# Split of the Vector engine's combined second-layernorm statistics and expert routing step into two separate steps per turn

A Trainium2 kernel in raw Bass, reviewed for correctness before it was run.

## The reference

~~~python
import numpy as np
import jax
import jax.numpy as jnp
def _softmax(x, axis=-1):
    return jax.nn.softmax(x, axis=axis)
def _gelu(x):
    return jax.nn.gelu(x, approximate=True)
def _silu(x):
    return jax.nn.silu(x)
def _sigmoid(x):
    return jax.nn.sigmoid(x)
def _layernorm(x, axis=-1, eps=1e-05):
    m = jnp.mean(x, axis=axis, keepdims=True)
    v = jnp.var(x, axis=axis, keepdims=True)
    return (x - m) / jnp.sqrt(v + eps)
def _scatter_add(tgt, idx, src, axis=0):
    return tgt.at[idx].add(src)
def _segment_sum(src, seg, n):
    return jax.ops.segment_sum(src, seg, n)
kernel_name = 'mk_adj_ffn_d1_adj_r2_e8e964'
def setup_inputs(seed: int=0):
    np.random.seed(seed)
    _w = jnp.asarray
    def _rec_inputs():
        import jax
        import jax.numpy as jnp
        _gk = jax.random.key(seed)
        x = -0.0002928 + 1 * jax.random.normal(jax.random.fold_in(_gk, 1), (32, 256, 128), jnp.float32)
        _a = jax.random.bernoulli(jax.random.fold_in(_gk, 2), 0.0625, (32, 256, 256))
        _af = _a.astype(jnp.float32)
        adj = _af
        _nm = jnp.ones((32, 256), dtype=bool)
        nodemask = jnp.where(_nm, 1.0, 0.0).astype(jnp.float32)
        return (x, adj, nodemask)
    x, adj, nodemask = _rec_inputs()
    def _L0_gnn_setup():
        import jax, jax.numpy as jnp
        import numpy as np
        B, N, IN_DIM, OUT_DIM = (8, 1024, 128, 128)
        EDGE_P = 0.02
        MASK_P = 0.9
        key = jax.random.key(seed)
        ks = jax.random.split(key, 8)
        x = jax.random.normal(ks[0], (B, N, IN_DIM), dtype=jnp.float32)
        adj = (jax.random.uniform(ks[1], (B, N, N)) < EDGE_P).astype(jnp.float32)
        mask = (jax.random.uniform(ks[2], (B, N)) < MASK_P).astype(jnp.float32)
        lim1 = 1.0 / np.sqrt(IN_DIM)
        W = jax.random.uniform(ks[3], (OUT_DIM, IN_DIM), minval=-lim1, maxval=lim1, dtype=jnp.float32)
        b = jax.random.uniform(ks[4], (OUT_DIM,), minval=-lim1, maxval=lim1, dtype=jnp.float32)
        lim2 = 1.0 / np.sqrt(2 * OUT_DIM)
        a1 = jax.random.uniform(ks[5], (OUT_DIM,), minval=-lim2, maxval=lim2, dtype=jnp.float32)
        a2 = jax.random.uniform(ks[6], (OUT_DIM,), minval=-lim2, maxval=lim2, dtype=jnp.float32)
        att_b = jax.random.uniform(ks[7], (), minval=-lim2, maxval=lim2, dtype=jnp.float32)
        return {'x': x, 'adj': adj, 'mask': mask, 'W': W, 'b': b, 'a1': a1, 'a2': a2, 'att_b': att_b}
    _L0_gnn_all = _L0_gnn_setup()
    _L0_gnn_in = {k: v for k, v in _L0_gnn_all.items() if k in ('W', 'b', 'a1', 'a2', 'att_b')}
    del _L0_gnn_all
    def _L0_ffn_setup():
        import jax, jax.numpy as jnp
        import numpy as np
        B, S, H, F, E, K = (8, 2048, 128, 256, 16, 2)
        EPS = 1e-05
        key = jax.random.key(seed)
        ks = jax.random.split(key, 9)
        sc = 0.02
        return {'x': jax.random.normal(ks[0], (B, S, H), dtype=jnp.float32), 'gate_w': jax.random.normal(ks[1], (H, E), dtype=jnp.float32) * sc, 'gate_b': jnp.zeros((E,), dtype=jnp.float32), 'w1': jax.random.normal(ks[2], (E, H, F), dtype=jnp.float32) * sc, 'b1': jnp.zeros((E, F), dtype=jnp.float32), 'w2': jax.random.normal(ks[3], (E, F, H), dtype=jnp.float32) * sc, 'b2': jnp.zeros((E, H), dtype=jnp.float32), 'gamma': jnp.ones((H,), dtype=jnp.float32), 'beta': jnp.zeros((H,), dtype=jnp.float32)}
    _L0_ffn_all = _L0_ffn_setup()
    _L0_ffn_in = {k: v for k, v in _L0_ffn_all.items() if k in ('gate_w', 'gate_b', 'w1', 'b1', 'w2', 'b2', 'gamma', 'beta')}
    del _L0_ffn_all
    return {'x': x, 'adj': adj, 'nodemask': nodemask, 'L0_gnn_W': _L0_gnn_in['W'], 'L0_gnn_b': _L0_gnn_in['b'], 'L0_gnn_a1': _L0_gnn_in['a1'], 'L0_gnn_a2': _L0_gnn_in['a2'], 'L0_gnn_att_b': _L0_gnn_in['att_b'], 'L0_ffn_gate_w': _L0_ffn_in['gate_w'], 'L0_ffn_gate_b': _L0_ffn_in['gate_b'], 'L0_ffn_w1': _L0_ffn_in['w1'], 'L0_ffn_b1': _L0_ffn_in['b1'], 'L0_ffn_w2': _L0_ffn_in['w2'], 'L0_ffn_b2': _L0_ffn_in['b2'], 'L0_ffn_gamma': _L0_ffn_in['gamma'], 'L0_ffn_beta': _L0_ffn_in['beta']}
def reference(x, adj, nodemask, L0_gnn_W, L0_gnn_b, L0_gnn_a1, L0_gnn_a2, L0_gnn_att_b, L0_ffn_gate_w, L0_ffn_gate_b, L0_ffn_w1, L0_ffn_b1, L0_ffn_w2, L0_ffn_b2, L0_ffn_gamma, L0_ffn_beta):
    import jax
    import jax.numpy as jnp
    def _L0_gnn_ref(x, adj, mask, W, b, a1, a2, att_b):
        import jax, jax.numpy as jnp
        import numpy as np
        B, N, IN_DIM, OUT_DIM = (8, 1024, 128, 128)
        EDGE_P = 0.02
        MASK_P = 0.9
        h = jnp.einsum('bni,di->bnd', x, W) + b
        s1 = h @ a1
        s2 = h @ a2
        logits = s1[:, :, None] + s2[:, None, :] + att_b
        att = jax.nn.sigmoid(logits) * adj
        att = att * mask[:, :, None] * mask[:, None, :]
        att = att / (jnp.sum(att, axis=-1, keepdims=True) + 1e-08)
        h_new = jnp.einsum('bij,bjd->bid', att, h)
        return h_new * mask[:, :, None]
    def _L0_ffn_ref(x, gate_w, gate_b, w1, b1, w2, b2, gamma, beta):
        import jax, jax.numpy as jnp
        import numpy as np
        B, S, H, F, E, K = (8, 2048, 128, 256, 16, 2)
        EPS = 1e-05
        gate_logits = x @ gate_w + gate_b
        topk_vals, topk_idx = jax.lax.top_k(gate_logits, K)
        topk_w = jax.nn.softmax(topk_vals, axis=-1)
        h = jax.nn.relu(jnp.einsum('bsh,ehf->bsef', x, w1) + b1)
        expert_out = jnp.einsum('bsef,efh->bseh', h, w2) + b2
        sel = jnp.take_along_axis(expert_out, topk_idx[:, :, :, None], axis=2)
        moe = jnp.sum(topk_w[..., None] * sel, axis=2)
        y = x + moe
        mu = jnp.mean(y, axis=-1, keepdims=True)
        var = jnp.var(y, axis=-1, keepdims=True)
        return (y - mu) / jnp.sqrt(var + EPS) * gamma + beta
    x = x + _L0_gnn_ref(_layernorm(x, axis=-1), adj, nodemask, L0_gnn_W, L0_gnn_b, L0_gnn_a1, L0_gnn_a2, L0_gnn_att_b)
    x = x + _L0_ffn_ref(_layernorm(x, axis=-1), L0_ffn_gate_w, L0_ffn_gate_b, L0_ffn_w1, L0_ffn_b1, L0_ffn_w2, L0_ffn_b2, L0_ffn_gamma, L0_ffn_beta)
    return x
_drawn_inputs = setup_inputs
def setup_inputs(seed=0):
    import zlib
    import numpy as np
    out = dict(_drawn_inputs(seed))
    spreads = {'L0_ffn_gate_b': (0.0, 0.1),
     'L0_ffn_b1': (0.0, 0.8),
     'L0_ffn_b2': (0.0, 0.1),
     'L0_ffn_gamma': (1.0, 0.2),
     'L0_ffn_beta': (0.0, 0.1)}
    factors = {'L0_gnn_a1': 8.0, 'L0_ffn_w1': 3.647, 'L0_ffn_w2': 2.863}
    for name, (base, spread) in spreads.items():
        noise = np.random.default_rng([zlib.crc32(name.encode()), seed]).standard_normal(out[name].shape)
        drawn = base * np.exp(spread * noise) if base else spread * noise
        out[name] = jnp.asarray(drawn.astype(out[name].dtype))
    for name, factor in factors.items():
        out[name] = (out[name] * factor).astype(out[name].dtype)
    return out
~~~

## The kernel before

This version passed the check below.

Parts that the change does not touch are left out, as marked.

~~~python
from contextlib import ExitStack
import concourse.bass as bass
from concourse import mybir
F32 = mybir.dt.float32
BF16 = mybir.dt.bfloat16
I32 = mybir.dt.int32
U32 = mybir.dt.uint32
ALU = mybir.AluOpType
ACT = mybir.ActivationFunctionType
AX = mybir.AxisListType.X
P = 128
D = 128
GRAPHS, NODES = 32, 256
TPG = NODES // P
PAIRS = GRAPHS // 2
TPP = 2 * TPG
TILES = GRAPHS * TPG
TOKENS = GRAPHS * NODES
XCHUNKS = ((0, 4), (4, 16), (16, 32), (32, 48), (48, 64))
TPX = max(hi - lo for lo, hi in XCHUNKS)
EXPERTS, HID, TOPK = 16, 256, 2
FC = HID // P
BT = 256
TPB = BT // P
IN_RING = 8
RING = 4
NBLK = -(-(TOKENS * TOPK // BT + EXPERTS) // IN_RING) * IN_RING
BTURNS = NBLK // IN_RING
CAP = TOKENS + BT
PAD_ROW = EXPERTS * CAP
TO, WEIGHT, FIRST = D, D + 1, D + 2
RW = D + 3
B1, B2 = HID + FC * D, HID + FC * D + FC
WCOLS = B2 + D
HA = D + 2
GT = 4
GROUPS = TILES // GT
CRING = 4
CTURNS = GROUPS // CRING
DVE_FROM = 3
LOOP_FROM, LOOP_TO = 4, PAIRS - 2
SCATTERS = TPP * TOPK
EPS = 1e-5
def begun(turn, ago=1):
    return not isinstance(turn, int) or turn >= ago
def valid(pair):
    return not isinstance(pair, int) or 0 <= pair < PAIRS
def build(nc, x, adj, nodemask, gnn_w, gnn_b, gnn_a1, gnn_a2, att_b, gate_w, gate_b, experts, gamma, beta, out):
    ctx = ExitStack()
    with ctx:
        def sb(name, shape, dt=F32):
            return ctx.enter_context(nc.sbuf_tensor(name, shape, dt))
        def sem(name):
            return ctx.enter_context(nc.semaphore(name))
        sorted_x = nc.dram_tensor("sorted_x", (PAD_ROW + BT, RW), F32, kind="Internal").ap()
        token_y = nc.dram_tensor("token_y", (TOKENS * TOPK, D), F32, kind="Internal").ap()
# ... lines 57 to 131 left out
        psum = ctx.enter_context(nc.psum_tensor("psum", [P, 8, 512], F32))
# ... lines 133 to 175 left out
        def _(sp):
# ... lines 177 to 198 left out
            for e in range(0, EXPERTS, 2):
                row = sp.value_load(fill_row[0:1, e:e + 1], min_val=0, max_val=PAD_ROW - BT)
                sp.dma_start(sorted_x[bass.ds(row, BT), :].rearrange("(p t) c -> p t c", t=TPB),
                             pad_rows[:, :, :]).then_inc(filled, 16)
            sp.wait_ge(table_done, 1)
            def load_block(k, q):
                b = k * IN_RING + q
                entry = sp.value_load(tab[0:1, bass.ds(b, 1)], min_val=0, max_val=PAD_ROW * EXPERTS + EXPERTS - 1)
                e = (entry & (EXPERTS - 1)).with_bounds(min_val=0, max_val=EXPERTS - 1)
                row = (entry >> (EXPERTS.bit_length() - 1)).with_bounds(min_val=0, max_val=PAD_ROW)
                if begun(k):
                    sp.wait_ge(yb_done, b - IN_RING + 1)
                    sp.sem_inc(sp_passed, 1)
                sp.dma_start(wb[:, q, :], experts[bass.ds(e, 1), :, :].rearrange("a p c -> p (a c)")
                             ).then_inc(block_in[q], 16)
                if not begun(k) and q == 0:
                    sp.wait_ge(filled, 16 * (EXPERTS + 1))
                    sp.wait_ge(scattered[0], 16 * SCATTERS * PAIRS // 2)
                    sp.wait_ge(scattered[1], 16 * SCATTERS * PAIRS // 2)
                sp.dma_start(xb[:, q, :, :], sorted_x[bass.ds(row, BT), :].rearrange("(p t) c -> p t c", t=TPB)
                             ).then_inc(block_in[q], 16)
            for q in range(IN_RING):
# ... lines 221 to 226 left out
            def load_group(k, q):
                g = k * CRING + q
                if begun(k):
                    sp.wait_ge(added, g - CRING + 1)
                sp.dma_start(got[:, q, :, :, :], token_v[:, bass.ds(g * GT, GT), :, :]).then_inc(got_in[q], 16)
            for q in range(CRING):
                load_group(0, q)
# ... lines 234 to 239 left out
        def _(pool):
# ... lines 241 to 246 left out
            g.memset(neg_half[:, :], -0.5).then_inc(const_done, 1)
            g.memset(eps_t[:, :], EPS).then_inc(const_done, 1)
            for k in range(TOPK):
                g.memset(xrow[:, :, k, :, FIRST], 1.0 - k).then_inc(const_done, 1)
            pool.wait_ge(pool_step, 3)
# ... lines 252 to 255 left out
            for dst, pattern, base, by_partition in (
                    (iota_e[:, :], [[1, EXPERTS]], 0, 0), (iota_p[:, :], [[0, 1]], 0, 1),
                    (first_row[:, :], [[CAP, EXPERTS]], 0, 0), (result_row[:, :, :], [[1, TOPK], [2 * P, TILES]], 0, 2),
                    (pad_rows[:, :, TO], [[2, TPB]], 2 * TOKENS, 2 * TPB)):
                g.iota(dst, pattern=pattern, base=base, channel_multiplier=by_partition,
                       allow_small_or_imprecise_dtypes=True).then_inc(const_done, 1)
            def rstd1_of(c):
                lo, hi = XCHUNKS[c]
                pool.wait_ge(stats1, c + 1)
                g.tensor_scalar(rs1[:, lo:hi], mv1[:, lo:hi, 1], EPS, None, ALU.add).then_inc(pool_step, 1)
                g.tensor_scalar(shift1[:, 0, lo:hi], mv1[:, lo:hi, 0], -1.0, None, ALU.mult).then_inc(pool_step, 1)
                pool.wait_ge(pool_step, 3 + 3 * c + 2)
                g.tensor_tensor(rstd1[:, lo:hi], rs1[:, lo:hi], neg_half[:, 0:hi - lo], ALU.pow).then_inc(pool_step, 1)
                pool.wait_ge(pool_step, 3 + 3 * c + 3)
                g.tensor_tensor(shift1[:, 1, lo:hi], shift1[:, 0, lo:hi], rstd1[:, lo:hi], ALU.mult
                                ).then_inc(rstd1_done, (hi - lo) // TPP)
            def rstd2(i):
                pool.wait_ge(stats2, i + 1)
                g.tensor_tensor(rs2[:, 1, :], rs2[:, 0, :], neg_half[:, 0:TPP], ALU.pow).then_inc(pool_step, 1)
                pool.wait_ge(pool_step, 3 + 3 * len(XCHUNKS) + i + 1)
                g.tensor_tensor(rs2[:, 3, :], rs2[:, 2, :], rs2[:, 1, :], ALU.mult).then_inc(rstd2_done, 1)
            def scatter(slot, tiles):
                for t in tiles:
                    for k in range(TOPK):
                        pool.indirect_dma_start(
                            sorted_x, bass.IndirectOffsetOnAxis(ap=rows[:, slot, t, k:k + 1], axis=0),
                            xrow[:, slot, k, t, :], None).then_inc(scattered[slot], 16)
            def turn(m, slot):
                if valid(m - 3):
                    pool.wait_ge(xrow_done, m - 2)
                    pool.wait_ge(rows_done, m - 2)
                    pool.sem_inc(pool_passed, 1)
                    scatter(slot, range(TPP - 1))
                if valid(m - 1):
                    rstd2(m - 1)
                if valid(m - 3):
                    scatter(slot, range(TPP - 1, TPP))
            for c in range(len(XCHUNKS)):
# ... lines 294 to 301 left out
            with pool.Fori(0, NBLK // RING) as k:
                for q in range(RING):
                    pool.wait_ge(yb_done, k * RING + q + 1)
                    pool.sem_inc(pool_passed, 1)
                    for t in range(TPB):
                        pool.indirect_dma_start(
                            token_y, bass.IndirectOffsetOnAxis(ap=y_row[:, q, t:t + 1], axis=0), yb[:, q, t, :], None,
                            bounds_check=TOKENS * TOPK - 1, oob_is_err=False).then_inc(yb_out[q], 16)
            def finish(k, q):
                i = k * CRING + q
                pool.wait_ge(z_done, i + 1)
                g.tensor_tensor(z[:, q, :, :], z[:, q, :, :], gamma_bc[:, None, :].broadcast_to([P, GT, D]), ALU.mult
                                ).then_inc(scaled, 1)
                if begun(k):
                    pool.wait_ge(res_out[q], 16 * k)
                pool.wait_ge(scaled, i + 1)
                g.tensor_tensor(res[:, q, 0:DVE_FROM, :], z[:, q, 0:DVE_FROM, :], xmid[:, bass.ds(i * GT, DVE_FROM), :],
                                ALU.add).then_inc(res_done, 1)
            for q in range(CRING):
                finish(0, q)
# ... lines 322 to 325 left out
        def _(act):
            for c, (lo, hi) in enumerate(XCHUNKS):
                if c == 1:
                    act.wait_ge(weights_in, 16 * 6)
                act.dma_start(xmid[:, lo:hi, :], x_v[:, lo:hi, :]).then_inc(x_in[c], 16)
            def norm1(i):
                act.wait_ge(rstd1_done, i + 1)
                if begun(i):
                    act.wait_ge(xT_done, i)
                for t in range(TPP):
                    tile = bass.ds(i * TPP + t, 1)
                    last = act.activation(xn[:, t, :], xmid[:, tile, :].rearrange("p a c -> p (a c)"), ACT.Identity,
                                          bias=shift1[:, 1, tile], scale=rstd1[:, tile])
                last.then_inc(xn_done, 1)
            def transposed2(i):
                act.wait_ge(x2T_done, i + 1)
                if begun(i):
                    act.wait_ge(gate_done, i)
                act.copy(xn2T[:, :], xT_ps).then_inc(x2T_copied, 1)
            def keep(i, slot):
                if begun(i, 2):
                    act.wait_ge(scattered[slot], free_after(i, slot))
                act.copy(xrow[:, slot, :, :, TO], result_row[:, :, bass.ds(i * TPP, TPP)])
                act.copy(xrow[:, slot, :, :, 0:D], xn2[:, None, :, :].broadcast_to([P, TOPK, TPP, D])).then_inc(x_kept, 1)
            def weigh(i, slot):
                act.wait_ge(chosen_done, i + 1)
                for k in range(TOPK):
                    last = act.activation(xrow[:, slot, k, :, WEIGHT], lead[:, :], ACT.Sigmoid, scale=1.0 - 2.0 * k)
                last.then_inc(xrow_done, 1)
            def transposed(i):
                act.wait_ge(xT_done, i + 1)
                if begun(i):
                    act.wait_ge(h_g, 2 * i)
                act.copy(xnT[:, :], xT_ps).then_inc(xT_copied, 1)
            def keep_h(i, p, slot):
                act.wait_ge(h_g, 2 * i + p + 1)
                if begun(i, 2):
                    act.wait_ge(agg_g, 2 * i + p - 3)
                act.copy(h_sb[:, slot, p, :, :], h_v).then_inc(h_sb_g, 1)
            def sigmoids(i, slot):
                act.wait_ge(s1_done, i + 1)
                for p in range(2):
                    act.wait_ge(h_sb_g, 2 * i + p + 1)
                    if begun(i):
                        act.wait_ge(att_g, 2 * i + p - 1)
                    for t in range(TPG):
# ... lines 372 to 374 left out
            def norm2(i):
                act.wait_ge(rstd2_done, i + 1)
                if begun(i):
                    act.wait_ge(x2T_done, i)
                    act.wait_ge(x_kept, i)
                for t in range(TPP):
                    last = act.activation(xn2[:, t, :], xmid[:, bass.ds(i * TPP + t, 1), :].rearrange("p a c -> p (a c)"),
                                          ACT.Identity, bias=rs2[:, 3, t:t + 1], scale=rs2[:, 1, t:t + 1])
                last.then_inc(xn2_done, 1)
            def turn(m, slot):
                if valid(m - 2):
                    transposed2(m - 2)
                if valid(m + 1):
                    keep_h(m + 1, 0, 1 - slot)
                if valid(m + 2):
                    norm1(m + 2)
                if valid(m + 1):
                    keep_h(m + 1, 1, 1 - slot)
                    sigmoids(m + 1, 1 - slot)
                if valid(m - 2):
                    keep(m - 2, slot)
                if valid(m + 2):
                    transposed(m + 2)
                if valid(m - 2):
                    weigh(m - 2, slot)
                if valid(m - 1):
                    norm2(m - 1)
            act.wait_ge(const_done, 13)
# ... lines 403 to 412 left out
            for e in range(1, EXPERTS, 2):
                row = act.value_load(fill_row[0:1, e:e + 1], min_val=0, max_val=PAD_ROW - BT)
                act.dma_start(sorted_x[bass.ds(row, BT), :].rearrange("(p t) c -> p t c", t=TPB),
                              pad_rows[:, :, :]).then_inc(filled, 16)
            def relu(k, q):
                b = k * IN_RING + q
                act.wait_ge(l1_done, b + 1)
                if begun(k) or q >= RING:
                    act.wait_ge(l2_done, b - RING + 1)
                for c in range(FC):
                    last = act.activation(hid[:, q % RING, c, :], psum[:, 2 + q % 2, c * BT:(c + 1) * BT], ACT.Relu,
                                          bias=wb[:, q, B1 + c:B1 + c + 1])
                last.then_inc(hid_done, 1)
                if begun(k) or q >= RING:
                    act.wait_ge(yb_done, b - RING + 1)
                for t in range(TPB):
# ... lines 429 to 439 left out
            def normalise(k, q):
                g = k * CRING + q
                act.wait_ge(shift_done, g + 1)
                if begun(k):
                    act.wait_ge(res_done, g - CRING + 1)
                    act.wait_ge(dve_added, g - CRING + 1)
# ... lines 446 to 449 left out
            def store_group(k, q):
                g = k * CRING + q
                act.wait_ge(res_done, g + 1)
                act.wait_ge(dve_added, g + 1)
                act.dma_start(out_v[:, bass.ds(g * GT, GT), :], res[:, q, :, :]).then_inc(res_out[q], 16)
            for q in range(CRING):
                deviation(0, q)
                normalise(0, q)
            store_group(0, 0)
            with act.Fori(1, CTURNS) as k:
                for q in range(CRING):
                    deviation(k, q)
                    normalise(k, q)
                    if q < CRING - 1:
                        store_group(k - 1, q + 1)
                    else:
                        store_group(k, 0)
            for q in range(1, CRING):
                store_group(CTURNS - 1, q)
        @block.vector
        def _(dve):
# ... lines 471 to 476 left out
            def setup():
                dve.wait_ge(weights_in, 16 * 6)
                v.tensor_copy(a1_bc[:, :], vec[:, 0:1].broadcast_to([P, P])).then_inc(setup_dve, 1)
                v.tensor_tensor(vec[:, 3:4], vec[:, 0:1], vec[:, 1:2], ALU.add).then_inc(setup_dve, 1)
                v.memset(h_bias[:, D:D + 1], 1.0).then_inc(setup_dve, 1)
                v.memset(w_aug[:, D:D + 1], 0.0).then_inc(setup_dve, 1)
# ... lines 483 to 488 left out
                v.tensor_copy(u1_bc[:, :], psum[:, 0, 2 * P:3 * P]).then_inc(setup_dve, 1)
                v.tensor_tensor(h_bias[:, D + 1:D + 2], psum[0:1, 0, P + 1:P + 2], att_b_sb[:, :], ALU.add
                                ).then_inc(setup_dve, 1)
                dve.wait_ge(dve_step, n)
                step(v.tensor_tensor(mask_sq[:, :], mask_t[:, :], mask_t[:, :], ALU.mult))
            def stats_of(c):
                lo, hi = XCHUNKS[c]
# ... lines 496 to 498 left out
                for t in range(lo, hi):
                    n = step(v.bn_stats(st1[:, t - lo, :], xmid[:, t, :]))
                dve.wait_ge(dve_step, n)
                for t in range(lo, hi):
                    last = v.bn_aggr(mv1[:, t, :], st1[:, t - lo, :])
                last.then_inc(stats1, 1)
            def attend(i, p, t):
                if t == 0:
                    dve.wait_ge(adjT_g, 2 * i + p + 1)
                    dve.wait_ge(sig_g, 2 * i + p + 1)
                    if begun(i):
                        dve.wait_ge(agg_g, 2 * i + p - 1)
                last = v.scalar_tensor_tensor(
                    out=att[:, p, t, :], in0=adjT_ps[:, p, t * NODES:(t + 1) * NODES],
                    scalar=mask_t[:, bass.ds((2 * i + p) * TPG + t, 1)], in1=sig[:, p, t, :], op0=ALU.mult, op1=ALU.mult)
                if t == TPG - 1:
                    last.then_inc(att_g, 1)
            def by_graph(cols, i):
                return cols[:, bass.ds(i * TPP, TPP)].rearrange("p (g t) -> p g t", t=TPG)
            def attention_and_residual(m):
                i, res, now = m - 1, valid(m - 1), valid(m)
                if res:
                    dve.wait_ge(agg_g, 2 * i + 2)
                    n = step(v.tensor_tensor(den[:, 0, :, :], agg_v[:, :, :, D], by_graph(mask_t, i), ALU.mult))
                if now:
                    attend(m, 0, 0)
                if res:
                    dve.wait_ge(dve_step, n)
                    n = step(v.tensor_scalar(den[:, 1, :, :], den[:, 0, :, :], 1e-8, None, ALU.add))
                if now:
                    attend(m, 0, 1)
                if res:
                    dve.wait_ge(dve_step, n)
                    n = step(v.reciprocal(den[:, 2, :, :], den[:, 1, :, :]))
                if now:
                    attend(m, 1, 0)
                if res:
                    dve.wait_ge(dve_step, n)
                    n = step(v.tensor_tensor(den[:, 3, :, :], den[:, 2, :, :], by_graph(mask_sq, i), ALU.mult))
                if now:
                    attend(m, 1, 1)
                if res:
                    dve.wait_ge(dve_step, n)
                    for t in range(TPP):
                        row = xmid[:, bass.ds(i * TPP + t, 1), :].rearrange("p a c -> p (a c)")
                        ins = v.scalar_tensor_tensor(out=row, in0=agg_v[:, t // TPG, t % TPG, 0:D],
                                                     scalar=den[:, 3, t // TPG, t % TPG:t % TPG + 1],
                                                     in1=row, op0=ALU.mult, op1=ALU.add)
                    ins.then_inc(xmid_done, 1)
            def variance_and_route(m):
                i, var, now = m - 1, valid(m - 1), valid(m - 2)
                if var:
                    dve.wait_ge(xmid_done, i + 1)
                    dve.sem_inc(dve_passed, 1)
                    for t in range(TPP):
                        n = step(v.bn_stats(st2[:, t, :], xmid[:, bass.ds(i * TPP + t, 1), :].rearrange("p a c -> p (a c)")))
                if now:
                    dve.wait_ge(gate_done, m - 1)
                    n = step(v.tensor_tensor(logits[:, :, :], gate_v, gate_b_bc[:, None, :].broadcast_to([P, TPP, EXPERTS]),
                                             ALU.add))
                if now:
                    dve.wait_ge(dve_step, n)
                    dve.sem_inc(dve_passed, 1)
                    for t in range(TPP):
                        n = step(v.max(m8[:, t, :], logits[:, t, :]))
                if var:
                    dve.wait_ge(dve_step, n - TPP if now else n)
                    dve.sem_inc(dve_passed, 1)
                    for t in range(TPP):
                        n = step(v.bn_aggr(mv2[:, t, :], st2[:, t, :]))
                if now:
                    dve.wait_ge(dve_step, n - TPP if var else n)
                    dve.sem_inc(dve_passed, 1)
                    for t in range(TPP):
                        n = step(v.max_index(i8[:, t, :], m8[:, t, :], logits[:, t, :]))
                    if begun(m - 2):
                        dve.wait_ge(xrow_done, m - 2)
                    v.tensor_tensor(lead[:, :], m8[:, :, 0], m8[:, :, 1], ALU.subtract)
                if var:
                    dve.wait_ge(dve_step, n - TPP if now else n)
                    v.tensor_scalar(rs2[:, 2, :], mv2[:, :, 0], -1.0, None, ALU.mult)
                    v.tensor_scalar(rs2[:, 0, :], mv2[:, :, 1], EPS, None, ALU.add).then_inc(stats2, 1)
                if now:
                    dve.wait_ge(dve_step, n)
                    n = step(v.tensor_tensor(
                        onehot[:, :, :, :],
                        i8[:, :, 0:TOPK].rearrange("p t (k a) -> p t k a", a=1).broadcast_to([P, TPP, TOPK, EXPERTS]),
                        iota_e[:, None, None, :].broadcast_to([P, TPP, TOPK, EXPERTS]), ALU.is_equal))
                    dve.wait_ge(dve_step, n)
                    v.tensor_tensor(chosen[:, :, :], onehot[:, :, 0, :], onehot[:, :, 1, :], ALU.add).then_inc(chosen_done, 1)
            def place(i, slot):
                dve.wait_ge(rank_done, i + 1)
                n = step(v.tensor_tensor(row_of[:, :, :], rank_v, count[:, None, :].broadcast_to([P, TPP, EXPERTS]), ALU.add))
                dve.wait_ge(dve_step, n)
                step(v.tensor_tensor(count[:, :], count[:, :], total_v, ALU.add))
                n = step(v.tensor_tensor(picked[:, :, :, :], onehot[:, :, :, :],
                                         row_of[:, :, None, :].broadcast_to([P, TPP, TOPK, EXPERTS]), ALU.mult))
                if begun(i, 2):
                    dve.wait_ge(scattered[slot], free_after(i, slot))
                dve.wait_ge(dve_step, n)
                with nc.allow_low_precision(reason="whole numbers below 2**24 are summed in float32, then stored as int32"):
                    v.tensor_reduce(rows[:, slot, :, :], picked[:, :, :, :], axis=AX, op=ALU.add).then_inc(rows_done, 1)
            def turn(m, slot):
                attention_and_residual(m)
                variance_and_route(m)
                if valid(m - 2):
                    place(m - 2, slot)
            stats_of(0)
            setup()
            for c in range(1, len(XCHUNKS) - 1):
                stats_of(c)
            turn(0, 0)
            stats_of(len(XCHUNKS) - 1)
            turn(1, 1)
            per = steps[0]
            turn(2, 0)
            per = steps[0] - per
            turn(3, 1)
            base = steps[0]
            with dve.Fori(0, (LOOP_TO - LOOP_FROM) // 2) as j:
                for s in range(2):
                    steps[0] = base + j * (2 * per) + s * per
                    turn(LOOP_FROM + 2 * j + s, (LOOP_FROM + s) % 2)
            steps[0] = base + per * (LOOP_TO - LOOP_FROM)
            for m in range(LOOP_TO, PAIRS + 2):
                turn(m, m % 2)
            dve.wait_ge(dve_step, steps[0])
            v.tensor_copy(fill_row[:, :], count[:, :]).then_inc(fill_done, 1)
            n = step(v.scalar_tensor_tensor(out=past[:, 0, :], in0=count[:, :], scalar=float(BT - 1), in1=first_row[:, :],
                                            op0=ALU.add, op1=ALU.subtract))
            dve.wait_ge(dve_step, n)
            n = step(v.tensor_copy(cnt_i[:, 0, :], past[:, 0, :]))
            dve.wait_ge(dve_step, n)
            n = step(v.tensor_scalar(cnt_i[:, 1, :], cnt_i[:, 0, :], BT.bit_length() - 1, None, ALU.arith_shift_right))
            dve.wait_ge(dve_step, n)
            n = step(v.tensor_copy(nblk[:, :], cnt_i[:, 1, :]))
            dve.wait_ge(dve_step, n)
            n = step(v.tensor_tensor_scan(last_blk[:, :], ones_f[:, 0:EXPERTS], nblk[:, :], 0.0, ALU.mult, ALU.add))
            dve.wait_ge(dve_step, n)
            n = step(v.tensor_scalar(past[:, 0, :], last_blk[:, :], iota_p[:, :], None, ALU.is_le))
            dve.wait_ge(dve_step, n)
            step(v.tensor_reduce(blk[:, 0:1], past[:, 0, :], axis=AX, op=ALU.add))
            n = step(v.tensor_tensor(past[:, 1, :], past[:, 0, :], nblk[:, :], ALU.mult))
            dve.wait_ge(dve_step, n)
            n = step(v.tensor_reduce(blk[:, 1:2], past[:, 1, :], axis=AX, op=ALU.add))
            dve.wait_ge(dve_step, n)
            step(v.tensor_scalar(blk[:, 3:4], blk[:, 0:1], float(EXPERTS - 1), None, ALU.min))
            step(v.tensor_scalar(blk[:, 4:5], blk[:, 0:1], float(EXPERTS), None, ALU.is_lt))
            n = step(v.tensor_tensor(blk[:, 2:3], iota_p[:, :], blk[:, 1:2], ALU.subtract))
            dve.wait_ge(dve_step, n)
            n = step(v.scalar_tensor_tensor(out=blk[:, 5:6], in0=blk[:, 2:3], scalar=float(BT), in1=blk[:, 4:5],
                                            op0=ALU.mult, op1=ALU.mult))
            dve.wait_ge(dve_step, n)
            n = step(v.scalar_tensor_tensor(out=blk[:, 6:7], in0=blk[:, 0:1], scalar=float(CAP), in1=blk[:, 5:6],
                                            op0=ALU.mult, op1=ALU.add))
            dve.wait_ge(dve_step, n)
            v.scalar_tensor_tensor(out=blk[:, 7:8], in0=blk[:, 6:7], scalar=float(EXPERTS), in1=blk[:, 3:4],
                                   op0=ALU.mult, op1=ALU.add).then_inc(table_cols, 1)
            dve.wait_ge(table_ps, 1)
            v.tensor_copy(tab[:, :], psum[0:1, 0, 0:P]).then_inc(table_done, 1)
            def block_x(k, q):
                b, h = k * IN_RING + q, q % RING
                dve.wait_ge(xbT_ps_done, b + 1)
                if begun(k) or q >= RING:
                    dve.wait_ge(l1_done, b - RING + 1)
                v.tensor_copy(xbT[:, h, :], psum[:, q % 2, 0:BT]).then_inc(xbT_done, 1)
            def block_y(b, q, earlier):
                h = q % RING
                if begun(earlier):
                    dve.wait_ge(yb_out[h], 16 * TPB * earlier)
                dve.wait_ge(l2_done, b + 1)
                n = step(v.tensor_tensor(
                    yb[:, h, :, :], psum[:, 4 + q % 2, 0:TPB * D].rearrange("p (t c) -> p t c", c=D),
                    wb[:, q, None, B2:B2 + D].broadcast_to([P, TPB, D]), ALU.add))
                v.tensor_copy(y_row[:, h, :], xb[:, q, :, TO])
                dve.wait_ge(first_done, b + 1)
                dve.wait_ge(dve_step, n)
                for t in range(TPB):
                    last = v.scalar_tensor_tensor(out=yb[:, h, t, :], in0=yb[:, h, t, :],
                                                  scalar=xb[:, q, t, WEIGHT:WEIGHT + 1],
                                                  in1=x_first[:, h, t, :], op0=ALU.mult, op1=ALU.add)
                last.then_inc(yb_done, 1)
            def add_beta(k):
                tiles = xmid[:, bass.ds(k * GT, GT), :]
                v.tensor_tensor(tiles, tiles, beta_bc[:, None, :].broadcast_to([P, GT, D]), ALU.add)
            base = steps[0]
            def turn_b(k, q):
# ... lines 686 to 702 left out
            for b in (NBLK - 2, NBLK - 1):
                block_y(b, b % IN_RING, b // RING)
            def add(k, q):
                dve.wait_ge(got_in[q], 16 * (k + 1))
                if begun(k):
                    dve.wait_ge(z_done, k * CRING + q - CRING + 1)
                v.tensor_tensor(y[:, q, :, :], got[:, q, :, 0, :], got[:, q, :, 1, :], ALU.add).then_inc(added, 1)
            def aggregate(q):
                for t in range(GT):
                    last = v.bn_aggr(mv3[:, q, t, :], st3[:, q, t, :])
                last.then_inc(y_done, 1)
            def stats(k, q):
                dve.wait_ge(added, k * CRING + q + 1)
                dve.sem_inc(dve_passed, 1)
                for t in range(GT):
                    step(v.bn_stats(st3[:, q, t, :], y[:, q, t, :]))
            def shift(g, q):
                dve.wait_ge(std_done, g + 1)
                n = step(v.reciprocal(rs3[:, q, 1, :], rs3[:, q, 0, :]))
                dve.wait_ge(dve_step, n)
                v.scalar_tensor_tensor(out=rs3[:, q, 2, :], in0=mv3[:, q, :, 0], scalar=-1.0, in1=rs3[:, q, 1, :],
                                       op0=ALU.mult, op1=ALU.mult).then_inc(shift_done, 1)
            def finish(k, q):
                g = k * CRING + q
                dve.wait_ge(scaled, g + 1)
                if begun(k):
                    dve.wait_ge(res_out[q], 16 * k)
                v.tensor_tensor(res[:, q, DVE_FROM:GT, :], z[:, q, DVE_FROM:GT, :],
                                xmid[:, bass.ds(g * GT + DVE_FROM, GT - DVE_FROM), :], ALU.add).then_inc(dve_added, 1)
            def turn_c(k, q):
                last_q = (q - 1) % CRING
                n = steps[0]
                add(k, q)
                dve.wait_ge(dve_step, n)
                dve.sem_inc(dve_passed, 1)
                aggregate(last_q)
                stats(k, q)
                shift(k * CRING + q - 1, last_q)
            add(0, 0)
            stats(0, 0)
            for q in range(1, CRING):
# ... lines 744 to 746 left out
            with dve.Fori(1, CTURNS) as k:
                for q in range(CRING):
                    steps[0] = base + ((k - 1) * CRING + q) * per
                    turn_c(k, q)
                    if q < CRING - 1:
                        finish(k - 1, q + 1)
                    else:
                        finish(k, 0)
            dve.wait_ge(dve_step, base + (GROUPS - CRING) * per)
# ... lines 756 to 761 left out
        def _(pe):
# ... lines 763 to 772 left out
            def transpose_x(i):
                pe.wait_ge(xn_done, i + 1)
                if begun(i, 4):
                    pe.wait_ge(x2T_copied, i - 3)
                for t in range(TPP):
                    last = tr(xT_ps[:, t * P:(t + 1) * P], xn[:, t, :], ident[:, :])
                last.then_inc(xT_done, 1)
            def transpose_adj(i):
                for p in range(2):
                    pe.wait_ge(adj_in_s[p], 16 * (i + 1))
                    if begun(i):
                        pe.wait_ge(att_g, 2 * i + p - 1)
                    for jt in range(TPG):
# ... lines 786 to 789 left out
            def project(i):
                pe.wait_ge(xT_copied, i + 1)
                for p in range(2):
                    if begun(i) or p:
                        pe.wait_ge(h_sb_g, 2 * i + p)
                    for t in range(TPG):
# ... lines 796 to 798 left out
                    if p == 0:
                        last.then_inc(h_g, 1)
                        if begun(i):
                            pe.wait_ge(sig_g, 2 * i)
                        mm(s1_ps, u1_bc[:, :], xnT[:, :], start=True, stop=True).then_inc(s1_done, 1)
                last.then_inc(h_g, 1)
            def aggregate(i, slot):
                if begun(i):
                    pe.wait_ge(xmid_done, i)
                for p in range(2):
                    pe.wait_ge(h_sb_g, 2 * i + p + 1)
# ... lines 810 to 821 left out
            def gate(i):
                if not begun(i):
                    pe.wait_ge(late_in, 16 * 4)
                pe.wait_ge(x2T_copied, i + 1)
                if begun(i):
                    pe.wait_ge(rows_done, i)
                for t in range(TPP):
                    last = mm(gate_v[:, t, :], xn2T[:, t * P:(t + 1) * P], gate_w_sb[:, :], start=True, stop=True)
                last.then_inc(gate_done, 1)
            def rank(i):
                pe.wait_ge(chosen_done, i + 1)
                for t in range(TPP):
                    for s in range(t):
                        mm(rank_v[:, t, :], ones[:, :], chosen[:, s, :], start=(s == 0), stop=False)
                    mm(rank_v[:, t, :], before[:, :], chosen[:, t, :], start=(t == 0), stop=True)
                for t in range(TPP):
                    last = mm(total_v, ones[:, :], chosen[:, t, :], start=(t == 0), stop=(t == TPP - 1))
                last.then_inc(rank_done, 1)
            def turn(m, slot):
                if valid(m - 2):
                    transpose_x2(m - 2, m + 2 if not isinstance(m, int) else min(m + 2, PAIRS))
                if valid(m + 1):
                    project(m + 1)
                if valid(m - 2):
                    gate(m - 2)
                if valid(m):
                    aggregate(m, slot)
                if valid(m - 2):
                    rank(m - 2)
                if valid(m + 2):
                    transpose_x(m + 2)
                if valid(m + 1):
                    transpose_adj(m + 1)
            transpose_x(0)
# ... lines 856 to 904 left out
def kernel(x, adj, nodemask, L0_gnn_W, L0_gnn_b, L0_gnn_a1, L0_gnn_a2, L0_gnn_att_b, L0_ffn_gate_w, L0_ffn_gate_b,
# ... lines 906 to 911 left out
    experts = np.concatenate([
        w1,
        w2.reshape(EXPERTS, FC, P, D).transpose(0, 2, 1, 3).reshape(EXPERTS, P, FC * D),
        b1.reshape(EXPERTS, FC, P).transpose(0, 2, 1),
        np.broadcast_to(b2[:, None, :], (EXPERTS, P, D)),
    ], axis=2)
    arrays = dict(
# ... lines 919 to 923 left out
    args = [nc.dram_tensor(name, a.shape, F32, kind="ExternalInput").ap() for name, a in arrays.items()]
    out = nc.dram_tensor("out_dram", (GRAPHS, NODES, D), F32, kind="ExternalOutput").ap()
# ... lines 926 to 928 left out
~~~

## The change

The interleaved `variance_and_route(m)` becomes two plain functions, `variance(i)` and `route(i)`, called one after the other in the Vector engine's `turn`. `variance(m - 1)` computes the second layernorm's mean and variance and signals `stats2` as early as it can. `route(m - 2)` then adds the gate bias, picks the top two experts and builds the one-hot matrices. The arithmetic and the number of counted steps per turn stay the same, so the loop's `dve_step` bookkeeping is untouched.

~~~diff
--- before.py
+++ after.py
@@ -544,49 +544,42 @@
                         ins = v.scalar_tensor_tensor(out=row, in0=agg_v[:, t // TPG, t % TPG, 0:D],
                                                      scalar=den[:, 3, t // TPG, t % TPG:t % TPG + 1],
                                                      in1=row, op0=ALU.mult, op1=ALU.add)
                     ins.then_inc(xmid_done, 1)
-            def variance_and_route(m):
-                i, var, now = m - 1, valid(m - 1), valid(m - 2)
-                if var:
-                    dve.wait_ge(xmid_done, i + 1)
-                    dve.sem_inc(dve_passed, 1)
-                    for t in range(TPP):
-                        n = step(v.bn_stats(st2[:, t, :], xmid[:, bass.ds(i * TPP + t, 1), :].rearrange("p a c -> p (a c)")))
-                if now:
-                    dve.wait_ge(gate_done, m - 1)
-                    n = step(v.tensor_tensor(logits[:, :, :], gate_v, gate_b_bc[:, None, :].broadcast_to([P, TPP, EXPERTS]),
-                                             ALU.add))
-                if now:
-                    dve.wait_ge(dve_step, n)
-                    dve.sem_inc(dve_passed, 1)
-                    for t in range(TPP):
-                        n = step(v.max(m8[:, t, :], logits[:, t, :]))
-                if var:
-                    dve.wait_ge(dve_step, n - TPP if now else n)
-                    dve.sem_inc(dve_passed, 1)
-                    for t in range(TPP):
-                        n = step(v.bn_aggr(mv2[:, t, :], st2[:, t, :]))
-                if now:
-                    dve.wait_ge(dve_step, n - TPP if var else n)
-                    dve.sem_inc(dve_passed, 1)
-                    for t in range(TPP):
-                        n = step(v.max_index(i8[:, t, :], m8[:, t, :], logits[:, t, :]))
-                    if begun(m - 2):
-                        dve.wait_ge(xrow_done, m - 2)
-                    v.tensor_tensor(lead[:, :], m8[:, :, 0], m8[:, :, 1], ALU.subtract)
-                if var:
-                    dve.wait_ge(dve_step, n - TPP if now else n)
-                    v.tensor_scalar(rs2[:, 2, :], mv2[:, :, 0], -1.0, None, ALU.mult)
-                    v.tensor_scalar(rs2[:, 0, :], mv2[:, :, 1], EPS, None, ALU.add).then_inc(stats2, 1)
-                if now:
-                    dve.wait_ge(dve_step, n)
-                    n = step(v.tensor_tensor(
-                        onehot[:, :, :, :],
-                        i8[:, :, 0:TOPK].rearrange("p t (k a) -> p t k a", a=1).broadcast_to([P, TPP, TOPK, EXPERTS]),
-                        iota_e[:, None, None, :].broadcast_to([P, TPP, TOPK, EXPERTS]), ALU.is_equal))
-                    dve.wait_ge(dve_step, n)
-                    v.tensor_tensor(chosen[:, :, :], onehot[:, :, 0, :], onehot[:, :, 1, :], ALU.add).then_inc(chosen_done, 1)
+            def variance(i):
+                dve.wait_ge(xmid_done, i + 1)
+                dve.sem_inc(dve_passed, 1)
+                for t in range(TPP):
+                    n = step(v.bn_stats(st2[:, t, :], xmid[:, bass.ds(i * TPP + t, 1), :].rearrange("p a c -> p (a c)")))
+                dve.wait_ge(dve_step, n)
+                dve.sem_inc(dve_passed, 1)
+                for t in range(TPP):
+                    n = step(v.bn_aggr(mv2[:, t, :], st2[:, t, :]))
+                dve.wait_ge(dve_step, n)
+                v.tensor_scalar(rs2[:, 2, :], mv2[:, :, 0], -1.0, None, ALU.mult)
+                v.tensor_scalar(rs2[:, 0, :], mv2[:, :, 1], EPS, None, ALU.add).then_inc(stats2, 1)
+            def route(i):
+                dve.wait_ge(gate_done, i + 1)
+                n = step(v.tensor_tensor(logits[:, :, :], gate_v, gate_b_bc[:, None, :].broadcast_to([P, TPP, EXPERTS]),
+                                         ALU.add))
+                dve.wait_ge(dve_step, n)
+                dve.sem_inc(dve_passed, 1)
+                for t in range(TPP):
+                    n = step(v.max(m8[:, t, :], logits[:, t, :]))
+                dve.wait_ge(dve_step, n)
+                dve.sem_inc(dve_passed, 1)
+                for t in range(TPP):
+                    n = step(v.max_index(i8[:, t, :], m8[:, t, :], logits[:, t, :]))
+                if begun(i):
+                    dve.wait_ge(xrow_done, i)
+                v.tensor_tensor(lead[:, :], m8[:, :, 0], m8[:, :, 1], ALU.subtract)
+                dve.wait_ge(dve_step, n)
+                n = step(v.tensor_tensor(
+                    onehot[:, :, :, :],
+                    i8[:, :, 0:TOPK].rearrange("p t (k a) -> p t k a", a=1).broadcast_to([P, TPP, TOPK, EXPERTS]),
+                    iota_e[:, None, None, :].broadcast_to([P, TPP, TOPK, EXPERTS]), ALU.is_equal))
+                dve.wait_ge(dve_step, n)
+                v.tensor_tensor(chosen[:, :, :], onehot[:, :, 0, :], onehot[:, :, 1, :], ALU.add).then_inc(chosen_done, 1)
             def place(i, slot):
                 dve.wait_ge(rank_done, i + 1)
                 n = step(v.tensor_tensor(row_of[:, :, :], rank_v, count[:, None, :].broadcast_to([P, TPP, EXPERTS]), ALU.add))
                 dve.wait_ge(dve_step, n)
@@ -599,9 +592,12 @@
                 with nc.allow_low_precision(reason="whole numbers below 2**24 are summed in float32, then stored as int32"):
                     v.tensor_reduce(rows[:, slot, :, :], picked[:, :, :, :], axis=AX, op=ALU.add).then_inc(rows_done, 1)
             def turn(m, slot):
                 attention_and_residual(m)
-                variance_and_route(m)
+                if valid(m - 1):
+                    variance(m - 1)
+                if valid(m - 2):
+                    route(m - 2)
                 if valid(m - 2):
                     place(m - 2, slot)
             stats_of(0)
             setup()
~~~

## The check

The check is the build for the chip, then a run in the instruction-level simulator with its race detector on. The run must end, and the outputs must be finite and agree with the reference within bounds. The ways it can end:

A. it passes
B. a data race: two accesses to the same memory (SBUF, PSUM or DRAM) that nothing orders, a PSUM bank conflict among them
C. a semaphore race: a wait that different increments can meet, or an increment or clear that is not ordered with a wait and can change what the wait sees
D. deadlock or hang: instructions wait on each other for ever, whether the build finds the cycle, the simulator stops, or the run times out
E. NaN or inf turns up in an output or on the way
F. wrong values: finite, but they differ from the reference by more than the check allows
G. a read of memory that was never written or still holds another tile's data, or an access out of bounds
H. the build refuses the kernel: no space, an operand or instruction that the hardware rules do not allow, or a check of the builder such as low-precision accumulation
I. the chip stops the program with an error

## The review, before the run

**Step counts.** A full turn still makes 4 `bn_stats`, 1 `logits`, 4 `max`, 4 `bn_aggr`, 4 `max_index` and 1 `onehot` step, so `per` and `base` still hold. `dve_passed` still gets 2 + 2 increments. Safe.

**Vector-only chains.** `st2` → `mv2` → `tensor_scalar` each have `dve.wait_ge(dve_step, n)` between them. `logits` → `m8` → `i8` → `onehot` → `chosen` are also waited. `lead` reads `m8` after the wait in front of `max_index`, and its reuse is held by `dve.wait_ge(xrow_done, i)`. Safe.

**Deadlock.** `variance(m-1)` now needs only `xmid_done`, and `stats2` rises earlier than before. `route(m-2)` waits on the same `gate_done` value, and no new edge closes a cycle.

**PSUM.** `gate_v` is still read after `gate_done` and released by `rows_done`. Unchanged.

**`rs2`, the place that deserves the least trust.** It is a single buffer shared by three engines:
- The Vector engine writes `rs2[:, 2, :]` and `rs2[:, 0, :]` and signals `stats2`.
- Pool's `rstd2` reads those rows and writes `rs2[:, 1, :]` and `rs2[:, 3, :]`.
- ScalarE's `norm2` reads rows 1 and 3 as scale and bias.

No wait names the release of `rs2`. Before the change it was implied. In turn m, `dve.wait_ge(gate_done, m - 1)` stood ahead of both `tensor_scalar` writes. `gate_done` ≥ m-1 means gate(m-2) ran. That needs `x2T_copied`, then `x2T_done`, `xn2_done`, norm2(m-2), and finally rstd2(m-2). So Pool and ScalarE had both finished with pair m-2 before pair m-1 was written.

Now `variance(m - 1)` writes `rs2` before `route(m - 2)` makes that wait.

Other possible orderings, with m = 2 (variance(1) against rstd2(0) and norm2(0)):
- `agg_g` ≥ 4 comes from aggregate(1), in PE turn 1. transpose_x2(0) is in PE turn 2.
- `adjT_g` ≥ 5 and 6 come from transpose_adj(2), also PE turn 1.
- `sig_g` ≥ 5 and 6 come from sigmoids(2) in ScalarE turn 1. norm2(0) is the last call of that turn, after the sigmoids.
- `xmid_done` is the Vector engine's own.
- `scattered` is waited only from pair 2 on, inside `place`, which runs after `variance`. In the steady state, place(m-3) in turn m-1 covers the scatter of pair m-5, which is Pool turn m-2 and reaches only rstd2(m-3).

No path leads from rstd2(0) to the writes of variance(1). Pool's reads of `rs2[:, 0, :]` and `rs2[:, 2, :]` are therefore unordered with the Vector engine's next writes.

There is a second pair. Pool's rstd2(m-1) waits for `stats2` ≥ m, which used to imply norm2(m-2) was done. Pool's other waits, `xrow_done` ≥ m-2 and `rows_done` ≥ m-2, reach weigh(m-3) and place(m-3). weigh(m-3) precedes norm2(m-2) in the same ScalarE turn. So writing `rs2[:, 1, :]` and `rs2[:, 3, :]` races with norm2(m-2) still reading them.

The Trainium skill's architecture overview states that engines run in parallel and synchronise only through semaphores, so Vector program order gives Pool and ScalarE nothing. Timing may often keep the values right, because the attention work sits between. A detector that asks for an ordering edge should still report `rs2`, as early as turn 2.

**Semaphore races.** `stats2` is incremented by one engine only and waited with monotone thresholds. Running ahead of the waiter is harmless.

**Numerics, shapes, dtypes.** Operands are the same as before.

Chances: A 5%, B 88%, C 2%, D 1%, E 1%, F 2%, G 0.5%, H 0.5%, I 0%.

Forecast: B

## The result

The version failed with a data race.

~~~text
RaceCondition: Single-core race (core 0)
WRITE(rs2) without proper synchronization with prior op READ(rs2) which is Pool instruction #43, but this WRITE is only synchronized with Pool instructions through #29.
Prior Instruction I-785 :  PL TensorTensor wait:S[pool_step]>=19 out=[dt.float32@rs2_set+12:[[16, 128], [1, 4]]] in=[dt.float32@rs2_set+8:[[16, 128], [1, 4]], dt.float32@rs2_set+4:[[16, 128], [1, 4]]] op=AluOpType.mult  update:S[rstd2_done]++1
Current Instruction I-2410 : DVE TensorScalarPtr wait:S[dve_step]>=91 out=[dt.float32@rs2_set+8:[[16, 128], [1, 4]]] in=[dt.float32@mv2_set:[[8, 128], [2, 4]], -1] op0=AluOpType.mult reverse0=False op1=AluOpType.bypass reverse1=False apply_transpose=False is_tensor_scalar_addr=False is_scalar_tensor_tensor=False is_tensor_tensor_scan=False negate_second_output=False 
~~~

## The repair

A later version passed the same check. Against the failing version:

~~~diff
--- before.py
+++ after.py
@@ -264,18 +264,20 @@
                 pool.wait_ge(stats1, c + 1)
                 g.tensor_scalar(rs1[:, lo:hi], mv1[:, lo:hi, 1], EPS, None, ALU.add).then_inc(pool_step, 1)
                 g.tensor_scalar(shift1[:, 0, lo:hi], mv1[:, lo:hi, 0], -1.0, None, ALU.mult).then_inc(pool_step, 1)
                 pool.wait_ge(pool_step, 3 + 3 * c + 2)
                 g.tensor_tensor(rstd1[:, lo:hi], rs1[:, lo:hi], neg_half[:, 0:hi - lo], ALU.pow).then_inc(pool_step, 1)
                 pool.wait_ge(pool_step, 3 + 3 * c + 3)
                 g.tensor_tensor(shift1[:, 1, lo:hi], shift1[:, 0, lo:hi], rstd1[:, lo:hi], ALU.mult
                                 ).then_inc(rstd1_done, (hi - lo) // TPP)
             def rstd2(i):
+                if begun(i):
+                    pool.wait_ge(xn2_done, i)
                 pool.wait_ge(stats2, i + 1)
                 g.tensor_tensor(rs2[:, 1, :], rs2[:, 0, :], neg_half[:, 0:TPP], ALU.pow).then_inc(pool_step, 1)
                 pool.wait_ge(pool_step, 3 + 3 * len(XCHUNKS) + i + 1)
                 g.tensor_tensor(rs2[:, 3, :], rs2[:, 2, :], rs2[:, 1, :], ALU.mult).then_inc(rstd2_done, 1)
             def scatter(slot, tiles):
                 for t in tiles:
                     for k in range(TOPK):
                         pool.indirect_dma_start(
                             sorted_x, bass.IndirectOffsetOnAxis(ap=rows[:, slot, t, k:k + 1], axis=0),
@@ -549,18 +551,20 @@
                 dve.wait_ge(xmid_done, i + 1)
                 dve.sem_inc(dve_passed, 1)
                 for t in range(TPP):
                     n = step(v.bn_stats(st2[:, t, :], xmid[:, bass.ds(i * TPP + t, 1), :].rearrange("p a c -> p (a c)")))
                 dve.wait_ge(dve_step, n)
                 dve.sem_inc(dve_passed, 1)
                 for t in range(TPP):
                     n = step(v.bn_aggr(mv2[:, t, :], st2[:, t, :]))
                 dve.wait_ge(dve_step, n)
+                if begun(i):
+                    dve.wait_ge(rstd2_done, i)
                 v.tensor_scalar(rs2[:, 2, :], mv2[:, :, 0], -1.0, None, ALU.mult)
                 v.tensor_scalar(rs2[:, 0, :], mv2[:, :, 1], EPS, None, ALU.add).then_inc(stats2, 1)
             def route(i):
                 dve.wait_ge(gate_done, i + 1)
                 n = step(v.tensor_tensor(logits[:, :, :], gate_v, gate_b_bc[:, None, :].broadcast_to([P, TPP, EXPERTS]),
                                          ALU.add))
                 dve.wait_ge(dve_step, n)
                 dve.sem_inc(dve_passed, 1)
                 for t in range(TPP):
~~~

## Which parts matter

Each of these was run through the same check:

- only the part of the repair at lines 273 to 273 (from `pool.wait_ge(stats2, i + 1)`) of the failing version: failed with a data race, as before
- only the part of the repair at lines 558 to 558 (from `v.tensor_scalar(rs2[:, 2, :], mv2[:, :, 0], -1.0, None, ALU.mult)`) of the failing version: failed with a data race, as before

## Why

The fault is the order of the two calls in the Vector engine's `turn`. `variance(m - 1)` writes `rs2` before `route(m - 2)` makes its wait `dve.wait_ge(gate_done, i + 1)`.

`rs2` is one buffer with no slots. The Vector engine writes rows 2 and 0. Pool's `rstd2` reads them and writes rows 1 and 3. ScalarE's `norm2` reads rows 1 and 3.

In the old function the line `dve.wait_ge(gate_done, m - 1)` stood ahead of both `tensor_scalar` writes. `gate_done` at m-1 means gate(m-2) has run. Behind gate(m-2) lie `x2T_copied`, the transpose of `xn2`, norm2(m-2) and rstd2(m-2). The wait was written to protect `gate_v`, and it also released `rs2`. The definition of `transpose_x2` is left out, but the old version passed, which agrees with this chain.

The message fits with numbers:
- The prior read waits for `pool_step` ≥ 19. In `rstd2` the threshold is 3 + 3·5 + i + 1, so i = 0.
- Its inputs at +8 and +4 are rows 2 and 1, its output at +12 is row 3. It is the `ALU.mult` of rstd2(0), which increments `rstd2_done`.
- The current write goes to +8, which is row 2, with the constant -1. It is the first `tensor_scalar` of `variance`.
- Its wait is `dve_step` ≥ 91. The printed steps before variance(1)'s writes are 64 `bn_stats`, 1 for `mask_sq`, 4 + 8 in turn 1 and 4 + 8 in turn 2, which make 89. Left-out lines can supply two more.
- variance(2) would need at least 13 + 12 more. variance(0) comes before rstd2(0), because rstd2(0) waits for its `stats2`. So the writer is variance(1) in `turn(2, 0)`.

Before that write the Vector engine waits for `agg_g`, `adjT_g`, `sig_g` and `xmid_done`. In turn 2 none of these reaches rstd2(0). The tool says the same: synchronised with Pool only through #29, while the read is #43.

The repair has two waits, and each closes one reuse:
- `dve.wait_ge(rstd2_done, i)` holds variance(i)'s writes to `rs2` until the last instruction of rstd2(i-1) has finished. That instruction itself waited on `pool_step` for the `ALU.pow`, so both Pool reads are covered. This removes the reported race.
- `pool.wait_ge(xn2_done, i)` holds rstd2(i) until norm2(i-1) has finished reading rows 1 and 3. The old `gate_done` wait gave this as well, through `stats2`.

Each wait alone still failed with a data race. With only the Pool wait, the reported pair is untouched. With only the Vector wait, the code leaves Pool's rstd2(1) writes unordered with norm2(0): sigmoids(2), the last ScalarE work that turn 2 of the Vector engine waits on before variance(1)'s writes, comes before norm2(0) in ScalarE's turn 1. The messages of those two runs are not shown, so that second pair rests on reading the code.

Both waits are real completion orderings, so the repair cures the race. Neither wait is idle. One wait for `xn2_done` ≥ i in `variance`, before the writes, should cover both reuses, since norm2(i-1) itself waits for rstd2(i-1); not run.

## On a chip

The Trainium skill's "Trainium Architecture — The Big Picture" says that engines run in parallel and meet only through semaphores, so a chip would not order these accesses either. If the Vector engine or Pool ran ahead, a pair could be normalised with the next pair's mean or variance or both, finite but wrong. Whether the real timing ever allows that is not run; much attention work stands between the Vector engine's `stats2` signal and its next writes to `rs2`.

## The review in hindsight

The review was right, in letter, buffer and turn. The deciding step was to ask what had released `rs2` before the change and to find `dve.wait_ge(gate_done, m - 1)` ahead of the writes.

It then went through the waits that remain ahead of the writes in turn 2 and set them against rstd2(0) and norm2(0). That gave "No path leads from rstd2(0) to the writes of variance(1)", which is the pair the tool reported.

It also named the second pair, Pool's writes of rows 1 and 3 against norm2's reads. The runs of the repair's parts support this, since neither wait was enough alone. The link through `xn2_done` in the old chain passes through a function whose definition is left out, and the review did not mark it as inferred; the passing old version and the repair's use of `xn2_done` agree with it.

## What to carry to other kernels

When interleaved code is split or reordered, list every wait that used to stand ahead of each write and ask which buffers it released, not only the one it names. For a single buffer passed along a chain of engines, check reuse at every hand-over: the first writer against the middle reader, and the middle writer against the last reader. Here neither of the repair's two waits was enough alone.
